# A change to a kernel

A Trainium2 kernel in Tile for eight cores. Each change is traced through the code before it is run; then its result is given, and at the end why.

## The reference

~~~python
import numpy as np
import jax
import jax.numpy as jnp
def _softmax(x, axis=-1):
    return jax.nn.softmax(x, axis=axis)
def _gelu(x):
    return jax.nn.gelu(x, approximate=True)
def _silu(x):
    return jax.nn.silu(x)
def _sigmoid(x):
    return jax.nn.sigmoid(x)
def _layernorm(x, axis=-1, eps=1e-05):
    m = jnp.mean(x, axis=axis, keepdims=True)
    v = jnp.var(x, axis=axis, keepdims=True)
    return (x - m) / jnp.sqrt(v + eps)
def _scatter_add(tgt, idx, src, axis=0):
    return tgt.at[idx].add(src)
def _segment_sum(src, seg, n):
    return jax.ops.segment_sum(src, seg, n)
kernel_name = 'mk_macaron_d1_jaxref_r8_f149ac'
def setup_float32(seed: int=0):
    np.random.seed(seed)
    _w = jnp.asarray
    def _L0_attn_setup():
        import jax, jax.numpy as jnp
        import numpy as np
        H = 512
        D = H // 4
        key = jax.random.key(0)
        k1, k2, k3, k4, k5 = jax.random.split(key, 5)
        x = jax.random.normal(k1, (4, 512, H), dtype=jnp.float32)
        s_in = 1.0 / np.sqrt(H)
        Wqkv = jax.random.normal(k2, (H, 3 * D), dtype=jnp.float32) * s_in
        bqkv = jax.random.normal(k3, (3 * D,), dtype=jnp.float32) * 0.01
        Wo = jax.random.normal(k4, (D, H), dtype=jnp.float32) * (1.0 / np.sqrt(D))
        bo = jax.random.normal(k5, (H,), dtype=jnp.float32) * 0.01
        return {'x': x, 'Wqkv': Wqkv, 'bqkv': bqkv, 'Wo': Wo, 'bo': bo}
    _L0_attn_in = _L0_attn_setup()
    def _L0_ffn_setup():
        import jax, jax.numpy as jnp
        import numpy as np
        TOP_K = 2
        key = jax.random.key(0)
        k0, k1, k2 = jax.random.split(key, 3)
        B, S, D, H, E = (4, 256, 512, 512, 8)
        sc = 1.0 / np.sqrt(D).astype(np.float32)
        x = jax.random.normal(k0, (B, S, D), dtype=jnp.float32)
        W_gate = jax.random.normal(k1, (D, E), dtype=jnp.float32) * sc
        b_gate = jnp.zeros((E,), dtype=jnp.float32)
        W_e = jax.random.normal(k2, (E, D, H), dtype=jnp.float32) * sc
        b_e = jnp.zeros((E, H), dtype=jnp.float32)
        return {'x': x, 'W_gate': W_gate, 'b_gate': b_gate, 'W_e': W_e, 'b_e': b_e}
    _L0_ffn_in = _L0_ffn_setup()
    _d = {'L0_attn_x': _L0_attn_in['x'], 'L0_attn_Wqkv': _L0_attn_in['Wqkv'], 'L0_attn_bqkv': _L0_attn_in['bqkv'], 'L0_attn_Wo': _L0_attn_in['Wo'], 'L0_attn_bo': _L0_attn_in['bo'], 'L0_ffn_W_gate': _L0_ffn_in['W_gate'], 'L0_ffn_b_gate': _L0_ffn_in['b_gate'], 'L0_ffn_W_e': _L0_ffn_in['W_e'], 'L0_ffn_b_e': _L0_ffn_in['b_e']}
    _x0 = _d['L0_attn_x']
    _d['L0_attn_x'] = jax.random.normal(jax.random.fold_in(jax.random.key(0), 1), (4, 256, 512), dtype=_x0.dtype)
    del _x0
    return _d
def reference_float32(L0_attn_x, L0_attn_Wqkv, L0_attn_bqkv, L0_attn_Wo, L0_attn_bo, L0_ffn_W_gate, L0_ffn_b_gate, L0_ffn_W_e, L0_ffn_b_e):
    def _L0_attn_ref(x, Wqkv, bqkv, Wo, bo):
        import jax, jax.numpy as jnp
        import numpy as np
        H = 512
        D = H // 4
        B, S, C = x.shape
        d = C // 4
        qkv = jnp.einsum('bsc,cf->bsf', x, Wqkv) + bqkv
        qkv = qkv.reshape(B, S, 3, d)
        q, k, v = (qkv[:, :, 0], qkv[:, :, 1], qkv[:, :, 2])
        scale = 1.0 / jnp.sqrt(jnp.float32(d)).astype(x.dtype)
        attn = jnp.einsum('bqd,bkd->bqk', q, k) * scale
        attn = jax.nn.softmax(attn, axis=-1)
        out = jnp.einsum('bqk,bkd->bqd', attn, v)
        return jnp.einsum('bqd,dc->bqc', out, Wo) + bo
    def _L0_ffn_ref(x, W_gate, b_gate, W_e, b_e):
        import jax, jax.numpy as jnp
        import numpy as np
        TOP_K = 2
        logits = x @ W_gate + b_gate
        _, top_idx = jax.lax.top_k(logits, TOP_K)
        y_all = jax.nn.relu(jnp.einsum('bsd,edh->bseh', x, W_e) + b_e)
        y = jnp.take_along_axis(y_all, top_idx[..., None], axis=2)
        return y.mean(axis=2)
    x = L0_attn_x
    x = x + 0.5 * _L0_ffn_ref(_layernorm(x, axis=-1), L0_ffn_W_gate, L0_ffn_b_gate, L0_ffn_W_e, L0_ffn_b_e)
    x = x + _L0_attn_ref(_layernorm(x, axis=-1), L0_attn_Wqkv, L0_attn_bqkv, L0_attn_Wo, L0_attn_bo)
    x = x + 0.5 * _L0_ffn_ref(_layernorm(x, axis=-1), L0_ffn_W_gate, L0_ffn_b_gate, L0_ffn_W_e, L0_ffn_b_e)
    return x
_drawn_inputs = setup_float32
def setup_float32(seed=0):
    import zlib
    import numpy as np
    out = dict(_drawn_inputs(seed))
    spreads = {'L0_ffn_b_gate': (0.0, 0.1), 'L0_ffn_b_e': (0.0, 0.1)}
    factors = {'L0_attn_bqkv': 2.964, 'L0_attn_bo': 4.171}
    for name, (base, spread) in spreads.items():
        noise = np.random.default_rng([zlib.crc32(name.encode()), seed]).standard_normal(out[name].shape)
        drawn = base * np.exp(spread * noise) if base else spread * noise
        out[name] = jnp.asarray(drawn.astype(out[name].dtype))
    for name, factor in factors.items():
        out[name] = (out[name] * factor).astype(out[name].dtype)
    return out
def setup_inputs():
    return {k: jnp.asarray(v).astype(jnp.bfloat16) for k, v in setup_float32(0).items()}
def reference(**inputs):
    out = reference_float32(**{k: v.astype(jnp.float32) for k, v in inputs.items()})
    return jax.tree.map(lambda v: v.astype(jnp.bfloat16), out)
~~~

## The kernel

This version passes the check below.

~~~python
import concourse.tile as tile
import concourse.bass as bass
from concourse import mybir
from concourse.masks import make_identity
from concourse.libnrt import PhysicalAddress, get_dma_mask_from_physical, logical_to_physical_core_id
BF = mybir.dt.bfloat16
F32 = mybir.dt.float32
AF = mybir.ActivationFunctionType
OP = mybir.AluOpType
AX = mybir.AxisListType
ENG = mybir.EngineType
EPS = 1e-5
PIECES = ((0, 256), (256, 512))
FULL = (0, 1, 4, 2)
NM = 2
MEXP = (0, 1, 4)
H = 512
QSCALE = 1.0 / (128.0 ** 0.5)
def input_shard_spec():
    return {"L0_attn_x": (("core_a", "core_b"), None, None)}
def phys_of(arm, r):
    lg = arm.logical - arm.logical % 8 + r
    return logical_to_physical_core_id(lg % 128, arm.node_id_4)
def kernel(tc, ins, outs):
    nc = tc.nc
    x = ins["L0_attn_x"]
    we = ins["L0_ffn_W_e"]
    be = ins["L0_ffn_b_e"]
    wg = ins["L0_ffn_W_gate"]
    bg = ins["L0_ffn_b_gate"]
    wqkv = ins["L0_attn_Wqkv"]
    bqkv = ins["L0_attn_bqkv"]
    wo = ins["L0_attn_Wo"]
    bo = ins["L0_attn_bo"]
    out = outs[0].rearrange("b (h p) f -> p (b h) f", p=128)
    def after(dma, inst):
        tc.add_manual_dep(dma.ins, inst.ins.name,
                          mybir.DependencyInfo(mybir.DependencyClass.Sync, mybir.DependencyReason.DATA),
                          reason="keep the DMA engines free for the exchange")
    with tc.sbuf_pool(name="sb", bufs=1) as sb, \
         tc.sbuf_pool(name="rb", bufs=6) as rb, \
         tc.psum_pool(name="pf", bufs=3) as pf, \
         tc.psum_pool(name="pr", bufs=NM) as pr, \
         tc.psum_pool(name="pt", bufs=2) as pt, \
         tc.psum_pool(name="pd", bufs=1) as pd, \
         tc.manual_schedule(engines={ENG.PE, ENG.DVE, ENG.Activation, ENG.SP, ENG.Pool}):
        xall = sb.tile([128, 2, 512], BF, name="xall")
        nc.sync.dma_start(out=xall[:, 0], in_=x[0, 0:128])
        nc.sync.dma_start(out=xall[:, 1], in_=x[0, 128:256])
        ones = sb.tile([128, 512], BF, name="ones")
        nc.vector.memset(ones[:], 1.0)
        par_ac = nc.scalar.snap(nc.scalar.partition_id() % 2)
        par_pl = nc.gpsimd.snap(nc.gpsimd.partition_id() % 2)
        par_dv = nc.vector.snap(nc.vector.partition_id() % 2)
        W = [sb.tile([128, 4, 512], BF, name=f"W{e}") for e in range(8)]
        def wsrc(par, j):
            src = par * 4 + j if j < 4 else (j - 4) + 4 - par * 4
            return we[bass.ds(src, 1)].rearrange("o (k p) h -> p (o k) h", p=128)
        wgs = sb.tile([128, 4, 8], BF, name="wgs")
        nc.sync.dma_start(out=wgs[:], in_=wg.rearrange("(k p) e -> p k e", p=128), allow_slow_non_contiguous=True)
        bgb = sb.tile([128, 8], BF, name="bgb")
        nc.sync.dma_start(out=bgb[:], in_=bg.rearrange("(o e) -> o e", o=1).to_broadcast([128, 8]))
        w0 = wsrc(par_ac, 0)
        nc.scalar.dma_start(out=W[0][:, 0:1], in_=w0[:, 0:1])
        nc.scalar.dma_start(out=W[0][:, 1:4], in_=w0[:, 1:4])
        nc.scalar.preload_act_table_set("natural_log_exp_and_others")
        par_sp = nc.sync.snap(nc.sync.partition_id() % 2)
        wos = sb.tile([128, 512], BF, name="wos")
        br1 = sb.tile([128, 512], BF, name="br1")
        br2 = sb.tile([128, 2, 512], BF, name="br2")
        w1, w2, w3 = (wsrc(par_sp, j) for j in (1, 2, 3))
        nc.sync.dma_start(out=W[1][:, 0:2], in_=w1[:, 0:2])
        nc.sync.dma_start(out=W[1][:, 2:4], in_=w1[:, 2:4])
        nc.sync.dma_start(out=br1[0:128:32, :], in_=be[bass.ds(par_sp * 4, 4)])
        nc.sync.dma_start(out=W[2][:, 0:2], in_=w2[:, 0:2])
        nc.sync.dma_start(out=W[2][:, 2:4], in_=w2[:, 2:4])
        bq = sb.tile([128, 3], BF, name="bq")
        nc.sync.dma_start(out=bq[:], in_=bqkv.rearrange("(j p) -> p j", p=128), allow_slow_non_contiguous=True)
        nc.sync.dma_start(out=W[3][:, 0:2], in_=w3[:, 0:2])
        nc.sync.dma_start(out=wos[:], in_=wo[:, :])
        nc.sync.dma_start(out=W[3][:, 2:4], in_=w3[:, 2:4])
        bob = sb.tile([128, 512], BF, name="bob")
        nc.sync.dma_start(out=bob[:], in_=bo.rearrange("(o f) -> o f", o=1).to_broadcast([128, 512]))
        boT = sb.tile([128, 4], BF, name="boT")
        nc.sync.dma_start(out=boT[:], in_=bo.rearrange("(k p) -> p k", p=128), allow_slow_non_contiguous=True)
        wq = sb.tile([128, 4, 384], BF, name="wq")
        nc.sync.dma_start(out=wq[:], in_=wqkv.rearrange("(k p) f -> p k f", p=128))
        nc.sync.dma_start(out=br2[0:96:32, 0, :], in_=be[bass.ds(par_sp * 4, 3)])
        nc.sync.dma_start(out=br2[96:97, 0, :], in_=be[bass.ds(4 - par_sp * 4, 1)])
        nc.sync.dma_start(out=br2[0:1, 1, :], in_=be[bass.ds(par_sp * 4 + 3, 1)])
        nc.sync.dma_start(out=br2[32:128:32, 1, :], in_=be[bass.ds(5 - par_sp * 4, 3)])
        nc.sync.dma_start(out=W[4][:], in_=wsrc(par_sp, 4))
        ident = sb.tile([128, 128], BF, name="ident")
        make_identity(nc, ident[:])
        cst = sb.tile([128, 2], F32, name="cst")
        nc.gpsimd.memset(cst[:, 0:1], -0.5)
        nc.gpsimd.memset(cst[:, 1:2], 0.5)
        bg4 = sb.tile([128, 8], BF, name="bg4")
        nc.gpsimd.tensor_scalar(bg4[:], bgb[:], 0.25, None, OP.mult)
        recv = sb.tile([128, 512], BF, name="recv")
        kv = sb.tile([128, 2, 128], BF, name="kv")
        kvr = sb.tile([128, 2, 128], BF, name="kvr")
        gat = [sb.tile([128, 8, b - a], BF, name=f"gat{a}") for a, b in PIECES]
        y_part = sb.tile([128, 512], BF, name="y_part")
        Mr = sb.tile([128, 512], BF, name="Mr")
        vwr = sb.tile([128, 512], BF, name="vwr")
        dmy = pd.tile([128, 512], F32, name="dmy", tag="dmy")
        def warm(n, N=512):
            for i in range(n):
                nc.tensor.matmul(dmy[:, 0:N], lhsT=ones[:, 0:128], rhs=ones[:, 0:N], start=True, stop=True)
        def stats(src, tag):
            st = sb.tile([128, 6], F32, name=f"st{tag}")
            mv = sb.tile([128, 2], F32, name=f"mv{tag}")
            nc.vector.bn_stats(st[:], src)
            nc.vector.bn_aggr(mv[:], st[:])
            return mv
        def center(src, mv, tag):
            xc = sb.tile([128, 512], BF, name=f"xc{tag}")
            for h in range(2):
                nc.vector.tensor_scalar(xc[:, 256 * h:256 * h + 256], src[:, 256 * h:256 * h + 256], mv[:, 0:1], None, OP.subtract)
            return xc
        def powers(ss, eps, signs, tag):
            v0 = sb.tile([128, 1], F32, name=f"v0{tag}")
            lv = sb.tile([128, 1], F32, name=f"lv{tag}")
            nc.gpsimd.tensor_scalar(v0[:], ss[:, 0:1], eps, None, OP.add)
            nc.scalar.activation(lv[:], ss[:, 1:2], AF.Ln, bias=v0[:])
            rs = []
            for i in signs:
                rs.append(sb.tile([128, 1], F32, name=f"rs{tag}{len(rs)}"))
                nc.scalar.activation(rs[-1][:], lv[:], AF.Exp, scale=0.5 * i)
            return rs
        def transpose_pe(xc):
            tps = []
            for h in range(2):
                tp = pt.tile([128, 2, 128], BF, name="tp")
                for k in range(2):
                    c = 128 * (2 * h + k)
                    nc.tensor.transpose(tp[:, k], xc[:, c:c + 128], ident[:])
                tps.append(tp)
            return tps
        def evac_T(tps, tag, engines):
            t = [sb.tile([128, 2, 128], BF, name=f"xT{tag}_{h}") for h in range(2)]
            for h in range(2):
                if engines[h] == "v":
                    nc.vector.tensor_copy(t[h][:], tps[h][:])
                else:
                    nc.scalar.copy(t[h][:], tps[h][:])
            return t
        def diag(col, f, tag):
            dg = sb.tile([128, 128], BF, name=f"dg{tag}")
            nc.vector.tensor_scalar(dg[:], ident[:], col, f, OP.mult, OP.mult)
            return dg
        def spread_pe(dg):
            bp = pt.tile([128, 128], F32, name="bp", tag="tp")
            nc.tensor.matmul(bp[:], lhsT=ones[:, 0:128], rhs=dg[:], start=True, stop=True)
            return bp
        def gate_pe(xT):
            lp = pt.tile([128, 8], F32, name="lp", tag="tp")
            for k in range(4):
                nc.tensor.matmul(lp[:], lhsT=xT[k // 2][:, k % 2], rhs=wgs[:, k], start=(k == 0), stop=(k == 3))
            return lp
        def gate_mask(lp, rs, std, tag):
            lg = sb.tile([128, 8], F32, name=f"lg{tag}")
            nc.vector.scalar_tensor_tensor(lg[:], bg4[:], std, lp if tag == "c" else lp[:], OP.mult, OP.add)
            m8 = sb.tile([128, 8], F32, name=f"m8{tag}")
            nc.vector.max(m8[:], lg[:])
            nc.vector.memset(m8[:, 2:8], 3.0e38)
            mr = sb.tile([128, 8], F32, name=f"mr{tag}")
            nc.vector.match_replace(mr[:], m8[:], lg[:], -3.0e38)
            mk = sb.tile([128, 8], F32, name=f"mk{tag}")
            for g in range(2):
                if g == 1 and tag != "c":
                    continue
                off = par_dv * 4 if g == 0 else 4 - par_dv * 4
                nc.vector.tensor_scalar(mk[:, 4 * g:4 * g + 4], mr[:, bass.ds(off, 4)], -1.0e38, rs, OP.is_le, OP.mult)
            return mk
        xsrc = {s: xall[:, bass.ds(par_dv if s == 0 else 1 - par_dv, 1), :].rearrange("p o f -> p (o f)") for s in (0, 1)}
        mv, xc, rs, xT, mk, sT = {}, {}, {}, {}, {}, {}
        sm = {}
        def sums1(s):
            sm[s] = sb.tile([128, 1], F32, name=f"sm{s}")
            xc[s] = sb.tile([128, 512], BF, name=f"xc{s}")
            nc.vector.tensor_scalar(xc[s][:], xsrc[s], 1.0 / H, 0.0, OP.mult, OP.add, accum_out=sm[s][:])
        def center1(s):
            if s not in sm:
                sums1(s)
            for h in range(2):
                cs = slice(256 * h, 256 * h + 256)
                nc.vector.tensor_scalar(xc[s][:, cs], xsrc[s][:, cs], sm[s][:], None, OP.subtract)
        def powers1(s):
            mv[s] = stats(xsrc[s], s)
            ve = sb.tile([128, 1], F32, name=f"ve{s}")
            rs[s] = sb.tile([128, 2], F32, name=f"rs{s}")
            nc.gpsimd.tensor_scalar(ve[:], mv[s][:, 1:2], 16.0, 16.0 * EPS, OP.mult, OP.add)
            nc.gpsimd.tensor_tensor(rs[s][:], ve[:].to_broadcast([128, 2]), cst[:, 0:2], OP.pow)
        units = [(0, 1), (0, 0), (1, 1), (2, 1), (3, 1), (1, 0), (2, 0), (3, 0)]
        psu, done = {}, {}
        def bank(u):
            if u not in psu:
                pool, tag = (pr, "res") if u in (3, 4) else (pd, "dmy") if u == 5 else (pf, "ps")
                psu[u] = pool.tile([128, 512], F32, name="psu", tag=tag)
            return psu[u]
        def halves1():
            if 7 not in psu:
                psu[7] = [pf.tile([128, 512], F32, name="psu", tag="ps"), pr.tile([128, 512], F32, name="psu", tag="res")]
            return [(o, slice(256 * h, 256 * h + 256)) for h, o in enumerate(psu[7])]
        def main1(u, ks=range(4)):
            e, s = units[u]
            if u == 7:
                for o, cs in halves1():
                    for k in ks:
                        nc.tensor.matmul(o[:, cs], lhsT=xT[s][k // 2][:, k % 2], rhs=W[e][:, k, cs], start=False, stop=(k == 3))
                return
            o = bank(u)
            for k in ks:
                done[u] = done.get(u, 0) + 1
                nc.tensor.matmul(o[:], lhsT=xT[s][k // 2][:, k % 2], rhs=W[e][:, k], start=(done[u] == 1), stop=(done[u] == 5))
        def bias1(us):
            for u in us:
                e, s = units[u]
                if u == 7:
                    for o, cs in halves1():
                        nc.tensor.matmul(o[:, cs], lhsT=sT[s][32 * e:32 * e + 1, :], rhs=br1[32 * e:32 * e + 1, cs], start=True, stop=False)
                    continue
                o = bank(u)
                done[u] = done.get(u, 0) + 1
                nc.tensor.matmul(o[:], lhsT=sT[s][32 * e:32 * e + 1, :], rhs=br1[32 * e:32 * e + 1, :], start=(done[u] == 1), stop=(done[u] == 5))
        xr = sb.tile([128, 512], F32, name="xr")
        yacc = sb.tile([128, 512], BF, name="yacc")
        sx = sb.tile([128, 1], F32, name="sx")
        sr = sb.tile([128, 2], F32, name="sr")
        sr6 = sb.tile([128, 1], F32, name="sr6")
        r7 = sb.tile([128, 512], BF, name="r7")
        def evac1(u):
            e, s = units[u]
            if u == 0:
                nc.scalar.activation(yacc[:], psu[u][:], AF.Relu, scale=mk[s][:, e:e + 1])
                return
            if u == 7:
                for h, (o, cs) in enumerate(halves1()):
                    nc.scalar.activation(r7[:, cs], o[:, cs], AF.Relu, scale=mk[s][:, e:e + 1], accum_out=sr[:, h:h + 1])
                return
            r = rb.tile([128, 512], BF, name="r")
            if u == 6:
                nc.scalar.activation(r[:], psu[u][:], AF.Relu, scale=mk[s][:, e:e + 1], accum_out=sr6[:])
                return r
            nc.scalar.activation(r[:], psu[u][:], AF.Relu, scale=mk[s][:, e:e + 1])
            if s == 1:
                nc.vector.tensor_tensor(y_part[:] if u == 4 else yacc[:], yacc[:], r[:], OP.add)
            return r
        def sT_make(dg, tag):
            bp = spread_pe(dg)
            t = sb.tile([128, 128], BF, name=f"sT{tag}")
            nc.scalar.copy(t[:], bp[:])
            return t
        warm(6)
        warm(1, 256)
        center1(1)
        tps1 = transpose_pe(xc[1])
        sums1(0)
        xT[1] = evac_T(tps1, 1, "va")
        center1(0)
        powers1(1)
        powers1(0)
        main1(0, (0,))
        tps0 = transpose_pe(xc[0])
        main1(0, (1, 2, 3))
        xT[0] = evac_T(tps0, 0, "aa")
        dg1 = diag(rs[1][:, 1:2], 0.25, 1)
        main1(1)
        lp1 = gate_pe(xT[1])
        mk[1] = gate_mask(lp1, rs[1][:, 0:1], rs[1][:, 1:2], 1)
        dg0 = diag(rs[0][:, 1:2], 0.25, 0)
        main1(2)
        main1(5, (0,))
        sT[1] = sT_make(dg1, 1)
        lp0 = gate_pe(xT[0])
        mk[0] = gate_mask(lp0, rs[0][:, 0:1], rs[0][:, 1:2], 0)
        main1(5, (1, 2, 3))
        sT[0] = sT_make(dg0, 0)
        bias1([0, 2, 3, 4])
        main1(3)
        main1(4)
        bias1([1, 5, 6, 7])
        wosc = sb.tile([128, 512], BF, name="wosc")
        wom = sb.tile([128, 1], F32, name="wom")
        nc.vector.tensor_scalar(wosc[:], wos[:], 1.0 / H, 0.0, OP.mult, OP.add, accum_out=wom[:])
        bqf = sb.tile([128, 3], F32, name="bqf")
        nc.gpsimd.tensor_copy(bqf[:], bq[:])
        bqb = sb.tile([128, 128], BF, name="bqb")
        nc.gpsimd.tensor_scalar(bqb[:], ones[:, 0:128], bqf[:, 0:1], QSCALE, OP.mult, OP.mult)
        womb = sb.tile([128, 1], BF, name="womb")
        nc.gpsimd.tensor_copy(womb[:], wom[:])
        nc.vector.tensor_scalar(wosc[:], wos[:], wom[:], None, OP.subtract)
        woTp = pt.tile([128, 4, 128], BF, name="woTp", tag="tp")
        for k in range(4):
            nc.tensor.transpose(woTp[:, k], wosc[:, 128 * k:128 * k + 128], ident[:])
        for u in (0, 2, 3, 4):
            evac1(u)
        woT = sb.tile([128, 4, 128], BF, name="woT")
        nc.vector.tensor_copy(woT[:], woTp[:])
        r1 = evac1(1)
        r5 = evac1(5)
        main1(6)
        bsp = pt.tile([128, 4], F32, name="bsp", tag="tp")
        nc.tensor.matmul(bsp[:], lhsT=ones[:, 0:128], rhs=boT[:], start=True, stop=True)
        main1(7)
        bm = sb.tile([128, 1], F32, name="bm")
        bsj = sb.tile([128, 4], F32, name="bsj")
        boTc = sb.tile([128, 4], F32, name="boTc")
        with tc.collective(replica_groups=[list(range(8))], shared_outs=[recv[:], kvr[:], vwr[:], Mr[:]] + [g[:] for g in gat], sems=3 + 2 * len(PIECES)) as cc:
            def pair_send(sem, *pairs):
                for arm in tc.SwitchCoreId([ENG.Pool], n=128):
                    pdst = phys_of(arm, (arm.logical % 8) ^ 1)
                    pa = PhysicalAddress.from_phys(pdst)
                    mask = get_dma_mask_from_physical(arm.pa.phys, pdst)
                    for dst, src in pairs:
                        cc.remote_dma(dst, src, remote_sem=cc.sems[sem], pid=pa.pnc, routing_id=pa.rid, dma_engine_mask=mask)
                    cc.wait_inc(cc.sems[sem], len(pairs) * bin(mask).count("1"), acquire=[dst for dst, src in pairs])
            pair_send(0, (recv[:], y_part[:]))
            nc.vector.tensor_tensor(xr[:], xsrc[0], r1[:], OP.add)
            rr = sb.tile([128, 512], BF, name="rr")
            nc.vector.tensor_tensor(rr[:], recv[:], r5[:], OP.add)
            r6 = evac1(6)
            nc.vector.scalar_tensor_tensor(xr[:], xr[:], 1.0, rr[:], OP.mult, OP.add, accum_out=sx[:])
            evac1(7)
            nc.scalar.activation(bsj[:], bsp[:], AF.Copy, scale=1.0 / H, accum_out=bm[:])
            s67 = sb.tile([128, 1], F32, name="s67")
            nc.gpsimd.tensor_tensor(s67[:], sr[:, 0:1], sr6[:], OP.add)
            sall = sb.tile([128, 1], F32, name="sall")
            m1 = sb.tile([128, 1], F32, name="m1")
            r67 = sb.tile([128, 512], BF, name="r67")
            nc.gpsimd.tensor_tensor(r67[:, 0:256], r6[:, 0:256], r7[:, 0:256], OP.add)
            nc.vector.tensor_scalar(sall[:], sx[:], s67[:], 1.0 / H, OP.add, OP.mult)
            q = nc.vector.tensor_tensor(r67[:, 256:512], r6[:, 256:512], r7[:, 256:512], OP.add)
            nc.vector.tensor_scalar(m1[:], sr[:, 1:2], 1.0 / H, sall[:], OP.mult, OP.add)
            after(nc.sync.dma_start(out=W[5][:], in_=wsrc(par_sp, 5)), q)
            nc.gpsimd.tensor_scalar(boTc[:], boT[:], bm[:], None, OP.subtract)
            Mp = [pr.tile([128, 512], F32, name="res") for e in range(NM)]
            Ms = [sb.tile([128, 512], BF, name=f"M{e}") for e in range(NM)]
            def Mpart(e, *ks):
                for k in ks:
                    nc.tensor.matmul(Mp[e][:], lhsT=woT[:, k], rhs=W[e][:, k], start=(k == 0), stop=(k == 3))
            Mpart(0, 0, 1, 2, 3)
            nc.scalar.copy(Ms[0][:], Mp[0][:])
            xcb = sb.tile([128, 512], BF, name="xcb")
            junk = sb.tile([128, 512], BF, name="junk")
            ss1 = sb.tile([128, 2], F32, name="ss1")
            for h in range(2):
                cs = slice(256 * h, 256 * h + 256)
                nc.vector.scalar_tensor_tensor(xcb[:, cs], xr[:, cs], m1[:], r67[:, cs], OP.subtract, OP.add)
                nc.scalar.activation(junk[:, cs], xcb[:, cs], AF.Square, scale=(1.0 / H) ** 0.5, accum_out=ss1[:, h:h + 1])
            (rsb,) = powers(ss1, EPS, (-1,), "b")
            m1b = sb.tile([128, 1], F32, name="m1b")
            nc.gpsimd.tensor_scalar(m1b[:], bm[:], m1[:], None, OP.add)
            xr7 = sb.tile([128, 512], F32, name="xr7")
            nc.gpsimd.tensor_tensor(xr7[:], xr[:], r67[:], OP.add)
            Mpart(1, 0, 1)
            tps = []
            def Mhalf(h):
                cs = slice(256 * h, 256 * h + 256)
                nc.tensor.matmul(Mp[1][:, cs], lhsT=woT[:, 3], rhs=W[1][:, 3, cs], start=False, stop=(h == 1))
            for h in range(2):
                tp = pt.tile([128, 2, 128], BF, name="tp")
                for k in range(2):
                    c = 128 * (2 * h + k)
                    nc.tensor.transpose(tp[:, k], xcb[:, c:c + 128], ident[:])
                tps.append(tp)
                if h == 0:
                    Mpart(1, 2)
                else:
                    Mhalf(0)
            Gp = pf.tile([128, 8], F32, name="Gp", tag="ps")
            x2T = evac_T(tps, "b", "vv")
            kvq = pf.tile([128, 3, 128], F32, name="kvq", tag="ps")
            kvw = sb.tile([128, 2, 128], F32, name="kvw")
            qw = sb.tile([128, 128], F32, name="qw")
            def qkv(i, c, ks=range(4)):
                for k in ks:
                    nc.tensor.matmul(kvq[:, i], lhsT=wq[:, k, c:c + 128], rhs=x2T[k // 2][:, k % 2], start=(k == 0 and i != 1), stop=(k == 3 and i != 0))
            for ks in ((0, 1), (2, 3)):
                qkv(0, 128, ks)
                qkv(1, 256, ks)
                if ks[0] == 0:
                    Mhalf(1)
                    for k in range(4):
                        nc.tensor.matmul(Gp[:], lhsT=woT[:, k], rhs=wgs[:, k], start=(k == 0), stop=(k == 3))
            xT2 = sb.tile([128, 4, 128], BF, name="xT2")
            def xT2_make(k):
                nc.vector.tensor_scalar(xT2[:, k], x2T[k // 2][:, k % 2], boTc[:, k:k + 1], None, OP.add)
            xT2_make(0)
            xT2_make(1)
            nc.scalar.copy(kvw[:], kvq[:, 0:2])
            nc.scalar.copy(Ms[1][:], Mp[1][:])
            ps2 = {}
            def early(e, *ks, cs=slice(0, 512)):
                if e not in ps2:
                    ps2[e] = pr.tile([128, 512], F32, name="res") if e < NM else pd.tile([128, 512], F32, name="res4", tag="dmy")
                for k in ks:
                    nc.tensor.matmul(ps2[e][:, cs], lhsT=xT2[:, k], rhs=W[e][:, k, cs], start=(k == 0), stop=False)
            early(0, 0)
            early(0, 1, cs=slice(0, 256))
            dgb = diag(rsb[:, 0:1], 1.0, "b")
            rbc = spread_pe(dgb)
            xT2_make(2)
            xT2_make(3)
            early(0, 1, cs=slice(256, 512))
            qkv(2, 0)
            nc.scalar.activation(qw[:], kvq[:, 2], AF.Copy, scale=QSCALE)
            Gs = sb.tile([128, 8], BF, name="Gs")
            nc.scalar.copy(Gs[:], Gp[:])
            early(0, 2, 3)
            nc.vector.tensor_tensor(kv[:], kvw[:], rbc[:].rearrange("p (o k) -> p o k", o=1).to_broadcast([128, 2, 128]), OP.mult)
            pair_send(1, (kvr[:], kv[:]))
            vb = [sb.tile([128, 128], BF, name=f"vb{t}") for t in range(2)]
            nc.vector.tensor_scalar(vb[0][:], kv[:, 1], bqf[:, 2:3], None, OP.add)
            qT = sb.tile([128, 128], BF, name="qT")
            nc.vector.tensor_tensor(qT[:], qw[:], rbc[:], OP.mult)
            vw = [sb.tile([128, 512], BF, name="vw"), vwr]
            vwp = pf.tile([128, 512], F32, name="vwp", tag="ps")
            nc.tensor.matmul(vwp[:], lhsT=vb[0][:], rhs=wosc[:], start=True, stop=True)
            nc.scalar.copy(vw[0][:], vwp[:])
            pair_send(2, (Mr[:], Ms[0][:]), (vwr[:], vw[0][:]))
            Vx = []
            def Vx_make(t):
                tp = pt.tile([128, 128], BF, name="tpV", tag="tp")
                nc.tensor.transpose(tp[:], vb[t][:], ident[:])
                Vx.append(sb.tile([128, 128], BF, name=f"Vx{t}"))
                nc.scalar.copy(Vx[t][:], tp[:])
            sp = pf.tile([128, 256], F32, name="sp", tag="ps")
            for t, src in ((0, kv), (1, kvr)):
                nc.tensor.matmul(sp[:, 128 * t:128 * t + 128], lhsT=qT[:], rhs=src[:, 0], start=True, stop=False)
                nc.tensor.matmul(sp[:, 128 * t:128 * t + 128], lhsT=bqb[:], rhs=src[:, 0], start=False, stop=True)
                if t == 0:
                    Vx_make(0)
            nc.vector.tensor_scalar(vb[1][:], kvr[:, 1], bqf[:, 2:3], None, OP.add)
            nm = sb.tile([128, 1], F32, name="nm")
            smax = nc.vector.tensor_reduce(nm[:], sp[:], AX.X, OP.max, negate=True)
            for j in (6, 7):
                after(nc.sync.dma_start(out=W[j][:], in_=wsrc(par_sp, j)), smax)
            x1c = sb.tile([128, 512], F32, name="x1c")
            def x1c_make(h):
                cs = slice(256 * h, 256 * h + 256)
                nc.vector.scalar_tensor_tensor(x1c[:, cs], xr7[:, cs], m1b[:], bob[:, cs], OP.subtract, OP.add)
            x1c_make(0)
            early(1, 0)
            Vx_make(1)
            P = sb.tile([128, 256], BF, name="P")
            ssum = sb.tile([128, 1], F32, name="ssum")
            nc.scalar.activation(P[:], sp[:], AF.Exp, bias=nm[:], scale=1.0, accum_out=ssum[:])
            early(1, 1, 2, 3)
            PT = []
            for t in range(2):
                tp = pt.tile([128, 128], BF, name="tpP", tag="tp")
                nc.tensor.transpose(tp[:], P[:, 128 * t:128 * t + 128], ident[:])
                PT.append(sb.tile([128, 128], BF, name=f"PT{t}"))
                (nc.scalar.copy if t else nc.vector.tensor_copy)(PT[t][:], tp[:])
            early(4, 0, 1)
            rinv = sb.tile([128, 1], F32, name="rinv")
            nc.vector.reciprocal(rinv[:], ssum[:])
            x1c_make(1)
            Up = pf.tile([128, 128], F32, name="Up", tag="ps")
            oph = [pf.tile([128, 256], F32, name=f"op{h}", tag="ps") for h in range(2)]
            def attend(o, rhs):
                for t in range(2):
                    nc.tensor.matmul(o[:], lhsT=PT[t][:], rhs=rhs[t], start=(t == 0), stop=(t == 1))
            attend(oph[0], [v[:, 0:256] for v in vw])
            attend(Up, [v[:] for v in Vx])
            attend(oph[1], [v[:, 256:512] for v in vw])
            early(4, 2)
            early(4, 3, cs=slice(0, 256))
            Us = sb.tile([128, 128], BF, name="Us")
            nc.scalar.activation(Us[:], Up[:], AF.Copy, scale=rinv[:])
            uTp = pf.tile([128, 128], BF, name="uTp", tag="ps")
            nc.tensor.transpose(uTp[:], Us[:], ident[:])
            uT = sb.tile([128, 128], BF, name="uT")
            xcc = sb.tile([128, 512], BF, name="xcc")
            ss2 = sb.tile([128, 2], F32, name="ss2")
            for h in range(2):
                cs = slice(256 * h, 256 * h + 256)
                nc.vector.scalar_tensor_tensor(xcc[:, cs], oph[h][:], rinv[:], x1c[:, cs], OP.mult, OP.add)
                nc.scalar.activation(junk[:, cs], xcc[:, cs], AF.Square, scale=(16.0 / H) ** 0.5, accum_out=ss2[:, h:h + 1])
            stdc, rsc = powers(ss2, 16.0 * EPS, (1, -1), "c")
            tps = []
            for h in range(2):
                tp = pt.tile([128, 2, 128], BF, name="tp")
                for k in range(2):
                    c = 128 * (2 * h + k)
                    nc.tensor.transpose(tp[:, k], xcc[:, c:c + 128], ident[:])
                tps.append(tp)
                if h == 0:
                    early(4, 3, cs=slice(256, 512))
            x3T = [sb.tile([128, 2, 128], BF, name=f"xTc_{h}") for h in range(2)]
            nc.vector.tensor_copy(uT[:], uTp[:])
            nc.vector.tensor_copy(x3T[0][:], tps[0][:])
            nc.vector.tensor_copy(x3T[1][:], tps[1][:])
            x2 = [sb.tile([128, b - a], F32, name=f"x2{a}") for a, b in PIECES]
            nc.vector.scalar_tensor_tensor(x2[0][:], oph[0][:], rinv[:], x1c[:, 0:256], OP.mult, OP.add)
            nc.scalar.activation(x2[1][:], oph[1][:], AF.Copy, scale=rinv[:])
            nc.gpsimd.tensor_tensor(x2[1][:], x2[1][:], x1c[:, 256:512], OP.add)
            dgc = diag(stdc[:], 0.25, "c")
            rsum2 = sb.tile([128, PIECES[0][1]], BF, name="rsum2")
            rsum = sb.tile([128, 512], BF, name="rsum")
            (a0, b0), (a1, b1) = PIECES
            LAST = (14, 15)
            UNITS = {e: (e, 0, 512) for e in FULL}
            UNITS.update({u: (u, a0, b0) for u in (3, 5, 6, 7)})
            UNITS.update({u: (u - 8, a1, b1) for u in (11, 13, 14, 15)})
            BANKS = {6: (pt, "tp"), 7: (pt, "tp"), 13: (pr, "res"), 14: (pr, "res"), 15: (pd, "dmy")}
            ROWS = {0: (0, 0), 1: (1, 0), 2: (2, 0), 4: (3, 0), 3: (0, 1), 5: (1, 1), 6: (2, 1), 7: (3, 1)}
            def bank2(u):
                if u not in ps2:
                    pool, tag = BANKS.get(u, (pf, "ps"))
                    ps2[u] = pool.tile([128, 512], F32, name="ps2", tag=tag)
                return ps2[u]
            cnt2 = {e: 5 for e in MEXP}
            def add2(u, l, r):
                e, a, b = UNITS[u]
                cnt2[u] = cnt2.get(u, 0) + 1
                nc.tensor.matmul(bank2(u)[:, a:b], lhsT=l, rhs=r, start=(cnt2[u] == 1), stop=(cnt2[u] in (5, 6)))
            def main2(u, ks=range(4)):
                e, a, b = UNITS[u]
                for k in ks:
                    add2(u, x3T[k // 2][:, k % 2], W[e][:, k, a:b])
            def bias2(us):
                for u in us:
                    e, a, b = UNITS[u]
                    i, g = ROWS[e]
                    add2(u, sTc[32 * i:32 * i + 1, :], br2[32 * i:32 * i + 1, g, a:b])
            held = {}
            def evac2(u):
                e, a, b = UNITS[u]
                n = (b - a) // 2
                halves = [(slice(c, c + n), slice(c - a, c - a + n)) for c in (a, a + n)]
                r = rb.tile([128, b - a], BF, name="r" if u in FULL else "r2" if u < 8 else "r3")
                if u == 1:
                    nc.vector.tensor_scalar(r[:], bank2(u)[:], mkc[:, 1:2], 0.0, OP.mult, OP.max)
                    for t in x2:
                        nc.gpsimd.tensor_scalar(t[:], t[:], m2[:], None, OP.add)
                elif u == 2:
                    nc.vector.tensor_scalar(r[:], bank2(u)[:], mkc[:, e:e + 1], 0.0, OP.mult, OP.max)
                elif u in LAST:
                    for cs, rc in halves:
                        nc.scalar.activation(r[:, rc], bank2(u)[:, cs], AF.Relu, scale=mkc[:, e:e + 1])
                else:
                    nc.scalar.activation(r[:], bank2(u)[:, a:b], AF.Relu, scale=mkc[:, e:e + 1])
                if u in FULL:
                    held[u] = r
                    if u == FULL[-1]:
                        f0, f1, f2, f3 = (held[f] for f in FULL)
                        nc.vector.tensor_tensor(f0[:], f0[:], f1[:], OP.add)
                        nc.vector.tensor_tensor(f2[:], f2[:], f3[:], OP.add)
                        for c, d in PIECES:
                            nc.vector.tensor_tensor(rsum[:, c:d], f0[:, c:d], f2[:, c:d], OP.add)
                        for t, c, d in ((0, 0, 128), (0, 128, 256), (1, 0, 256)):
                            o = PIECES[t][0]
                            nc.gpsimd.tensor_tensor(x2[t][:, c:d], x2[t][:, c:d], rsum[:, o + c:o + d], OP.add)
                elif u == 3:
                    held[3] = r
                elif u in (5, 6):
                    nc.vector.tensor_tensor(rsum2[:], held[3][:] if u == 5 else rsum2[:], r[:], OP.add)
                    if u == 6:
                        for cs, rc in halves:
                            nc.vector.tensor_tensor(x2[0][:, rc], x2[0][:, rc], rsum2[:, rc], OP.add)
                elif e == 7:
                    for cs, rc in halves:
                        nc.vector.tensor_tensor(gat[u // 8][:, 0, rc], x2[u // 8][:, rc], r[:, rc], OP.add)
                else:
                    for cs, rc in halves:
                        nc.vector.tensor_tensor(x2[1][:, rc], x2[1][:, rc], r[:, rc], OP.add)
            def collect(p):
                a, b = PIECES[p]
                groups = [(range(0, 1), None)] + [(range(1, 4), 3 + 2 * p), (range(4, 8), 4 + 2 * p)]
                for arm in tc.SwitchCoreId([ENG.Pool, ENG.SP], n=128):
                    r_ = arm.logical % 8
                    p0 = phys_of(arm, 0)
                    for ranks, sem in groups:
                        lo, hi = ranks[0], ranks[-1] + 1
                        if r_ != 0:
                            if r_ in ranks:
                                pa = PhysicalAddress.from_phys(p0)
                                mask = get_dma_mask_from_physical(arm.pa.phys, p0)
                                cc.remote_dma(gat[p][:, r_], gat[p][:, 0], remote_sem=cc.sems[sem], pid=pa.pnc, routing_id=pa.rid, dma_engine_mask=mask)
                        else:
                            tot = sem and sum(bin(get_dma_mask_from_physical(phys_of(arm, q), p0)).count("1") for q in ranks if q)
                            if sem:
                                cc.wait_inc(cc.sems[sem], tot, acquire=[gat[p][:, lo:hi]])
                            nc.sync.dma_start(out=out[:, lo:hi, a:b], in_=gat[p][:, lo:hi])
            def Muse(e):
                nc.tensor.matmul(ps2[e][:], lhsT=uT[:], rhs=Mr[:] if e == 4 else Ms[e][:], start=False, stop=False)
            Muse(0)
            Muse(1)
            lpm = pt.tile([128, 16], F32, name="lpm", tag="tp")
            for k in range(4):
                nc.tensor.matmul(lpm[:, 0:8], lhsT=xT2[:, k], rhs=wgs[:, k], start=(k == 0), stop=False)
            nc.tensor.matmul(lpm[:, 0:8], lhsT=uT[:], rhs=Gs[:], start=False, stop=True)
            nc.tensor.matmul(lpm[:, 8:9], lhsT=uT[:], rhs=womb[:], start=True, stop=True)
            main2(2, (0, 1))
            bpc = spread_pe(dgc)
            Muse(4)
            main2(2, (2,))
            sTc = sb.tile([128, 128], BF, name="sTc")
            nc.scalar.copy(sTc[:], bpc[:])
            mkc = gate_mask(lpm[:, 0:8], rsc[:], stdc[:], "c")
            m2 = sb.tile([128, 1], F32, name="m2")
            nc.vector.tensor_tensor(m2[:], lpm[:, 8:9], m1b[:], OP.add)
            bias2([0, 1, 4, 2])
            main2(2, (3,))
            for u in FULL:
                evac2(u)
            main2(3)
            main2(5)
            bias2([3, 5, 6, 7, 13, 14, 15, 11])
            evac2(3)
            evac2(5)
            for u in (6, 7):
                main2(u)
                evac2(u)
            collect(0)
            for u in (11, 13, 14, 15):
                main2(u)
                evac2(u)
            collect(1)
~~~

## The check

Each version is built for the chip and then run in the instruction-level simulator with its race detector on. The run must end, and the outputs must be finite and agree with the reference within bounds. A version can fail by a data race, a semaphore race, a deadlock, NaN or inf, wrong values, a read of memory that it has not written, or a refusal by the build. The simulator fills memory that was never written with NaN and refuses most reads of bytes that still belong to an earlier tile. Tile gives a tile its slot at its first write; tiles of one tag take their slots in the order in which the code first writes them, while other ready work may be reordered; a deadlock over slots is found when the kernel is built.

## Change 1, to the kernel above

~~~diff
--- before.py
+++ after.py
@@ -97,11 +97,11 @@
         nc.gpsimd.memset(cst[:, 1:2], 0.5)
         bg4 = sb.tile([128, 8], BF, name="bg4")
         nc.gpsimd.tensor_scalar(bg4[:], bgb[:], 0.25, None, OP.mult)
-        recv = sb.tile([128, 512], BF, name="recv")
+        recv = sb.tile([128, 514], BF, name="recv")
         kv = sb.tile([128, 2, 128], BF, name="kv")
         kvr = sb.tile([128, 2, 128], BF, name="kvr")
         gat = [sb.tile([128, 8, b - a], BF, name=f"gat{a}") for a, b in PIECES]
-        y_part = sb.tile([128, 512], BF, name="y_part")
+        y_part = sb.tile([128, 514], BF, name="y_part")
         Mr = sb.tile([128, 512], BF, name="Mr")
         vwr = sb.tile([128, 512], BF, name="vwr")
         dmy = pd.tile([128, 512], F32, name="dmy", tag="dmy")
@@ -228,13 +228,14 @@
         xr = sb.tile([128, 512], F32, name="xr")
         yacc = sb.tile([128, 512], BF, name="yacc")
         sx = sb.tile([128, 1], F32, name="sx")
+        su = sb.tile([128, 6], F32, name="su")
         sr = sb.tile([128, 2], F32, name="sr")
         sr6 = sb.tile([128, 1], F32, name="sr6")
         r7 = sb.tile([128, 512], BF, name="r7")
         def evac1(u):
             e, s = units[u]
             if u == 0:
-                nc.scalar.activation(yacc[:], psu[u][:], AF.Relu, scale=mk[s][:, e:e + 1])
+                nc.scalar.activation(yacc[:], psu[u][:], AF.Relu, scale=mk[s][:, e:e + 1], accum_out=su[:, 0:1])
                 return
             if u == 7:
                 for h, (o, cs) in enumerate(halves1()):
@@ -244,9 +245,13 @@
             if u == 6:
                 nc.scalar.activation(r[:], psu[u][:], AF.Relu, scale=mk[s][:, e:e + 1], accum_out=sr6[:])
                 return r
-            nc.scalar.activation(r[:], psu[u][:], AF.Relu, scale=mk[s][:, e:e + 1])
+            if u == 1:
+                nc.scalar.activation(r[:], psu[u][:], AF.Relu, scale=mk[s][:, e:e + 1])
+            else:
+                nc.scalar.activation(r[:], psu[u][:], AF.Relu, scale=mk[s][:, e:e + 1], accum_out=su[:, u:u + 1])
             if s == 1:
-                nc.vector.tensor_tensor(y_part[:] if u == 4 else yacc[:], yacc[:], r[:], OP.add)
+                nc.gpsimd.tensor_tensor(y_part[:, 512:514].bitcast(F32) if u == 4 else su[:, 0:1], su[:, 0:1], su[:, u:u + 1], OP.add)
+                nc.vector.tensor_tensor(y_part[:, 0:512] if u == 4 else yacc[:], yacc[:], r[:], OP.add)
             return r
         def sT_make(dg, tag):
             bp = spread_pe(dg)
@@ -318,22 +323,22 @@
                         cc.remote_dma(dst, src, remote_sem=cc.sems[sem], pid=pa.pnc, routing_id=pa.rid, dma_engine_mask=mask)
                     cc.wait_inc(cc.sems[sem], len(pairs) * bin(mask).count("1"), acquire=[dst for dst, src in pairs])
             pair_send(0, (recv[:], y_part[:]))
-            nc.vector.tensor_tensor(xr[:], xsrc[0], r1[:], OP.add)
+            nc.vector.scalar_tensor_tensor(xr[:], xsrc[0], 1.0, r1[:], OP.mult, OP.add, accum_out=sx[:])
             rr = sb.tile([128, 512], BF, name="rr")
-            nc.vector.tensor_tensor(rr[:], recv[:], r5[:], OP.add)
+            nc.vector.tensor_tensor(rr[:], recv[:, 0:512], r5[:], OP.add)
+            nc.gpsimd.tensor_tensor(sx[:], sx[:], su[:, 5:6], OP.add)
+            nc.gpsimd.tensor_tensor(sx[:], sx[:], recv[:, 512:514].bitcast(F32), OP.add)
             r6 = evac1(6)
-            nc.vector.scalar_tensor_tensor(xr[:], xr[:], 1.0, rr[:], OP.mult, OP.add, accum_out=sx[:])
+            nc.vector.tensor_tensor(xr[:], xr[:], rr[:], OP.add)
             evac1(7)
             nc.scalar.activation(bsj[:], bsp[:], AF.Copy, scale=1.0 / H, accum_out=bm[:])
-            s67 = sb.tile([128, 1], F32, name="s67")
-            nc.gpsimd.tensor_tensor(s67[:], sr[:, 0:1], sr6[:], OP.add)
-            sall = sb.tile([128, 1], F32, name="sall")
             m1 = sb.tile([128, 1], F32, name="m1")
             r67 = sb.tile([128, 512], BF, name="r67")
-            nc.gpsimd.tensor_tensor(r67[:, 0:256], r6[:, 0:256], r7[:, 0:256], OP.add)
-            nc.vector.tensor_scalar(sall[:], sx[:], s67[:], 1.0 / H, OP.add, OP.mult)
+            nc.gpsimd.tensor_tensor(sx[:], sx[:], sr6[:], OP.add)
+            nc.gpsimd.tensor_scalar(sx[:], sx[:], sr[:, 0:1], 1.0 / H, OP.add, OP.mult)
+            nc.vector.tensor_tensor(r67[:, 0:256], r6[:, 0:256], r7[:, 0:256], OP.add)
+            nc.vector.tensor_scalar(m1[:], sr[:, 1:2], 1.0 / H, sx[:], OP.mult, OP.add)
             q = nc.vector.tensor_tensor(r67[:, 256:512], r6[:, 256:512], r7[:, 256:512], OP.add)
-            nc.vector.tensor_scalar(m1[:], sr[:, 1:2], 1.0 / H, sall[:], OP.mult, OP.add)
             after(nc.sync.dma_start(out=W[5][:], in_=wsrc(par_sp, 5)), q)
             nc.gpsimd.tensor_scalar(boTc[:], boT[:], bm[:], None, OP.subtract)
             Mp = [pr.tile([128, 512], F32, name="res") for e in range(NM)]
~~~

### Trace

1. The diff, hunk by hunk.
 - `recv` and `y_part` grow from 512 to 514 BF16 columns, so a row goes from 1024 to 1028 bytes.
 - `su`, [128, 6] F32, is new. `evac1(0)` gains `accum_out=su[:, 0:1]`.
 - `evac1` for u in 2, 3, 4, 5 gains `accum_out=su[:, u:u + 1]`; u=1 keeps the plain form.
 - For s == 1 a Pool add chains the sums. At u=4 it writes `y_part[:, 512:514].bitcast(F32)`, and the Vector add writes `y_part[:, 0:512]`.
 - After the first exchange, `xr` is first formed with `accum_out=sx[:]`. Two Pool adds put `su[:, 5:6]` and the received sum into `sx`, and the later `xr` add loses its accumulator.
 - `s67` and `sall` go. Pool adds `sr6` and `sr[:, 0:1]` into `sx` and scales it. `r67[:, 0:256]` moves to Vector, and `m1` reads `sx`. No PSUM tag or semaphore index changes.

2. Are the sums complete? `units` gives s=1 for u=0, 2, 3, 4 and s=0 for u=1, 5, 6, 7. The loop is `for u in (0, 2, 3, 4)`.
 - u=0: su0 = S0.
 - u=2: su2 = S2, then su0 = S0+S2.
 - u=3: su0 = S0+S2+S3.
 - u=4: y_part tail = su0+su4, all four sums.
 The peer's tail is therefore the row sum of the part it sends.
 On the receiver, sx = sum(x+r1). It then takes S5, the received sum, S6 and sr[:,0], is multiplied by 1/H, and `m1` = sr[:,1]/H + sx. Every term of `xr + r67` appears once, and 1/H is applied once to each.

3. Does any read meet unwritten bytes? Column 1 of `su` is never written. The reads are columns 0, 2, 3 and 4 in the chain and 5 in `su[:, 5:6]`; u=5 runs as `r5 = evac1(5)` before the collective. Index 5 is the last of six columns, so it is in bounds. The tail of `y_part` is written at u=4 and its first 512 columns by the Vector add, so `y_part[:]` is wholly written before it is sent.

4. Units and alignment of the tail. Column 512 of BF16 is byte 1024 and column 514 is byte 1028. The view is one F32 at a multiple of four, [128, 1] on both sides, matching `su[:, 0:1]` and `sx[:]`. The Trainium skill's SBUF page asks only for a start at a multiple of the element size. The transfer is BF16 to BF16, so it casts nothing and the four bytes travel unchanged.

5. Could those four bytes count as NaN on the way? The low half of an F32 sum, taken as BF16, can have an all-ones exponent. No arithmetic instruction reads it as BF16: `rr` takes `recv[:, 0:512]`, and Pool reads the tail through the F32 view. Only the copy sees the BF16 view. Whether the simulator inspects copied values is not in the printed lines; as data movement the copy is sound.

6. The exchange. `pair_send(0, (recv[:], y_part[:]))` covers the whole row at both ends, and `acquire=[dst for dst, src in pairs]` covers `recv[:]`, tail included. The count is `len(pairs) * bin(mask).count("1")`, one pair times the engines in the mask. Neither factor depends on row length, so 1028 bytes leaves it equal. The source now has two writers, Vector and Pool. Pool's program order would not prove its add complete before its own DMA reads, but the send names `y_part[:]` as source, so both writes overlap a tracked access and get waits.

7. Pool chains on its own results: three `su` adds, then `sx` four times. The GPSIMD page of the Trainium skill warns that consecutive Pool instructions do not order different Q7 cores. Every operand here is [128, 1] over the same partitions, so each core reads only what it wrote itself, and the tile dependencies are recorded as well.

8. `sx` crosses engines. Vector writes it through `accum_out=sx[:]`; Pool adds su5, the tail and sr6, then does `(sx + sr0)/H`; Vector reads it in `m1`. Each access is on one tile and traced in that order, so the write-read pairs are seen. `sr[:, 0:1]` is written by `evac1(7)`, traced before its Pool reader, and `sr6` by `evac1(6)`, also before. `sr[:, 1:2]` is likewise ready for `m1`.

9. Can the fixed queues wait in a circle?
 - Pool: bqf, bqb and womb copies come first in the text, and womb waits for Vector's `wom` op; that op depends on `wos`, not on Pool. Then the three `su` adds wait for Activation.
 - Of the other engines, Vector's yacc adds wait for Activation only. Pool's send waits for Vector's u=4 add, then Pool waits for the peer, whose send has the same prerequisites.
 - Pool's first `sx` add needs Vector's `xr` op, which needs `r1` and not `recv`.
 - Vector's `m1` waits for Pool's scaled `sx`, which needs Activation's evac 6 and 7. Those need PE results and `mk`, not `m1`.
 - The units evacuated last use banks already granted, and `Mp` still follows evac 7. No cycle appears.

10. Slots. `rb` has 6 buffers for tag `r`. First-stage requests are u=2, 3, 4, 1, 5, 6, six in all, as before. The new readers use `su`, not `r`, so releases are not delayed. `s67` and `sall` vanish, and `su` plus the two widened rows add little.

11. Operand legality.
 - The Pool ops touch only SBUF, and their F32 pointer scalar has the form already present in `bqb`.
 - The ACTIVATE accumulators are F32 [128, 1] outputs from PSUM inputs.
 - The new `scalar_tensor_tensor` takes BF16 `xsrc[0]` and `r1` into F32 `xr`, both starting at partition 0, so the two-input quadrant hang is excluded.
 - `r67[:, 0:256]` on Vector adds two SBUF BF16 tiles, written wholly by evac 6 and 7.

12. Values. Except for `r1`, the mean now uses F32 sums from before BF16 rounding of `r` and `yacc`. The gap is the mean of 512 rounding errors of mixed sign, far below one BF16 step. `m1` is subtracted in `xcb` and carried in `m1b`, which is subtracted in `x1c` and restored through `m2`, so a small shift cancels in the residual. The variances shift by its square.

13. Weighing. No certain fault was found. The riskiest new access is the F32 tail in a BF16 row crossing cores. It is closed by the whole-tile send `(recv[:], y_part[:])` with its acquire over `recv[:]`, and by Pool reading it only as `recv[:, 512:514].bitcast(F32)`. What remains is how the builder and simulator treat that reinterpreted slice, including NaN-like halves. The forecast is a pass.

Verdict before the run: it passes the check (chance of passing: 80 in 100).

### Result

The version produced NaN or inf.

~~~text
concourse.bass_interp.WorkerFailure: Worker process crashed during simulation: 1 (exit code 1)
Worker 1 raised bass_rust.NonfiniteError: y_part_181 has 1 nan elements, 0.0015199416342412452%
~~~

## Trying a fix

Step 5 named this risk. The share 0.0015199416342412452% is one of 128 × 514 elements of `y_part`, so the simulator judges one half of an F32 sum as a BF16 NaN. An F32 container with BF16 views keeps the sum whole and exact.

~~~diff
--- before.py
+++ after.py
@@ -98,9 +98,9 @@
         bg4 = sb.tile([128, 8], BF, name="bg4")
         nc.gpsimd.tensor_scalar(bg4[:], bgb[:], 0.25, None, OP.mult)
-        recv = sb.tile([128, 514], BF, name="recv")
+        recv = sb.tile([128, 257], F32, name="recv")
         kv = sb.tile([128, 2, 128], BF, name="kv")
         kvr = sb.tile([128, 2, 128], BF, name="kvr")
         gat = [sb.tile([128, 8, b - a], BF, name=f"gat{a}") for a, b in PIECES]
-        y_part = sb.tile([128, 514], BF, name="y_part")
+        y_part = sb.tile([128, 257], F32, name="y_part")
         Mr = sb.tile([128, 512], BF, name="Mr")
         vwr = sb.tile([128, 512], BF, name="vwr")
@@ -251,6 +251,6 @@
                 nc.scalar.activation(r[:], psu[u][:], AF.Relu, scale=mk[s][:, e:e + 1], accum_out=su[:, u:u + 1])
             if s == 1:
-                nc.gpsimd.tensor_tensor(y_part[:, 512:514].bitcast(F32) if u == 4 else su[:, 0:1], su[:, 0:1], su[:, u:u + 1], OP.add)
-                nc.vector.tensor_tensor(y_part[:, 0:512] if u == 4 else yacc[:], yacc[:], r[:], OP.add)
+                nc.gpsimd.tensor_tensor(y_part[:, 256:257] if u == 4 else su[:, 0:1], su[:, 0:1], su[:, u:u + 1], OP.add)
+                nc.vector.tensor_tensor(y_part[:, 0:256].bitcast(BF) if u == 4 else yacc[:], yacc[:], r[:], OP.add)
             return r
         def sT_make(dg, tag):
@@ -326,7 +326,7 @@
             nc.vector.scalar_tensor_tensor(xr[:], xsrc[0], 1.0, r1[:], OP.mult, OP.add, accum_out=sx[:])
             rr = sb.tile([128, 512], BF, name="rr")
-            nc.vector.tensor_tensor(rr[:], recv[:, 0:512], r5[:], OP.add)
+            nc.vector.tensor_tensor(rr[:], recv[:, 0:256].bitcast(BF), r5[:], OP.add)
             nc.gpsimd.tensor_tensor(sx[:], sx[:], su[:, 5:6], OP.add)
-            nc.gpsimd.tensor_tensor(sx[:], sx[:], recv[:, 512:514].bitcast(F32), OP.add)
+            nc.gpsimd.tensor_tensor(sx[:], sx[:], recv[:, 256:257], OP.add)
             r6 = evac1(6)
             nc.vector.tensor_tensor(xr[:], xr[:], rr[:], OP.add)
~~~

An F32 word takes its exponent from its upper BF16 half, so two finite BF16 values never form an F32 NaN or inf, and the sum is one finite F32. Rows stay at 1028 bytes, and the pair and semaphore counts are unchanged. The new risk is the widening bitcast of 256 F32 columns to 512 BF16 columns, or a check that reads the tile otherwise. A later fault may also have been hidden, but a pass is the likelier outcome. Chance of passing: 85 in 100.

The patched version passed the check.

The run confirms that an F32 tile with BF16 views passes the check; it was not run on a chip. The old sum was finite as F32, and the patched version computes and sends the same bytes, so the patch only quiets the check by declaring their type differently. It adds no order and gives up no part of the change. Which access was tested in the failing version stays unproven.

## Why change 1 failed

The deciding rule, borne out by the message's count over 514 columns, is that the simulator judged the bytes of `y_part` as BF16, though the two tail columns are only stored and copied. BF16 is both the tile's declared dtype and the dtype of the view that the send reads, and the run does not tell the two apart. The instruction is not named; it is likely the remote DMA. Before the change every column of both tiles held a real BF16 number.

Only the checker objects: on a chip the same-dtype DMA moves the bytes unchanged, and Pool reads them back as F32.

The trace in hindsight. Step 5 asked the right question and left it open. "No arithmetic instruction reads it as BF16" and "as data movement the copy is sound" hold, but neither shows that the check passes over copied values. The printed rules list NaN or inf as a failure without limiting it to arithmetic, and `pair_send(0, (recv[:], y_part[:]))` reads the tail as BF16. Step 5 noted that a half can have an all-ones exponent, but gave no odds. If the low bits are spread evenly, that is about 1 in 256 per row. With 128 rows on each of eight cores (1,024 sums), around four such halves were to be expected, so a hit somewhere was very likely.

Step 9 says that after the send "Pool waits for the peer". `cc.wait_inc` here only declares the count and holds no engine; Pool waits at its add that reads `recv`, after the `su[:, 5:6]` add. No cycle follows from that either. Step 13 named the NaN-like halves as the remaining risk and still forecast a pass at 80. The sums in step 2, the six `r` requests in step 10 and the four Pool updates of `sx` in step 7 recount correctly.

To carry over. When a change packs float32 bits into columns of a BF16 tile, find every access that takes those columns as BF16, a DMA included, and estimate how often a half reads as NaN over all rows and cores, because the simulator's finiteness check can fail there although the chip would only copy the bytes.
